# Graph attention layer and two graph-transformer layers over device-sorted edges

A Trainium2 kernel in raw Bass, and a series of changes to it. Each change is traced through the code, then its result is given.

The kernel places E = 53125 edges into T = 440 columns of 128 partitions by destination node, using one-hot matmuls to count and rank the keys and indirect DMAs from the gpsimd queue to scatter rows into `sorted_d`. Layer 0 gathers keys and values in NG = 110 groups of TG = 4 columns, finds each node's maximum logit with scans, and takes the exponential in `S0`. `b_vector`, `b_scalar` and `b_tensor` then build one-hot tiles `R` (four slots) and weighted values `vw0` (two slots) and add them by matmuls with `start=False` into PSUM slots of VW0 columns, at places read from `off0`. Two further layers repeat gather, weighting and summation with `ring`, `vw` and `wts`. Every engine has its own program, and hand-written semaphores such as `s_R0`, `s_vw0`, `s_wb` and `s_sum0` order all sharing.

## The inputs

The reference program's inputs, by name, type and shape:

~~~text
x: float32 [3125, 64]
src: int32 [53125]
dst: int32 [53125]
edge_attr_8: float32 [53125, 8]
L0_gnn_Wq: float32 [64, 64]
L0_gnn_bq: float32 [64]
L0_gnn_Wk: float32 [64, 64]
L0_gnn_bk: float32 [64]
L0_gnn_Wv: float32 [64, 64]
L0_gnn_bv: float32 [64]
L0_gnn_Wo: float32 [64, 64]
L0_gnn_bo: float32 [64]
L1_gnn_W_P_w: float32 [64, 128]
L1_gnn_W_P_b: float32 [128]
L1_gnn_W_pos: float32 [1, 128]
L1_gnn_qT: float32 [2, 128, 128]
L1_gnn_kT: float32 [2, 128, 128]
L1_gnn_vT: float32 [2, 128, 128]
L1_gnn_ln_scale: float32 [2, 128]
L1_gnn_ln_bias: float32 [2, 128]
L1_gnn_inv_w: float32 [128, 64]
L1_gnn_inv_b: float32 [64]
~~~

## The kernel

This version passes the check below. Parts that the changes do not touch are left out, as marked.

~~~python
import itertools
from contextlib import ExitStack
import concourse.bass as bass
from concourse import mybir
P = 128
N = 3125
E = 53125
D0, H0 = 64, 8
DM, H1 = 128, 4
LAYERS = 2
NB = -(-N // P)
NPAD = NB * P
TG = 4
SLOTS = 4
RING = 10
HI = 32
W0P = 2 + H0
VW0 = 96
PB = 512 // VW0
NP = -(-NB // PB)
BIG = 1.0e38
CB = 4
EC = -(-E // P)
TAIL = E - (EC - 1) * P
EG = 4
NEG = EC // EG
QUAD = 4
SIZES = [1, 1, 2, 2, 3] + [QUAD] * 23 + [2, 1]
ENDS = list(itertools.accumulate(SIZES))
NQ = len(SIZES)
T = 440
NG = T // TG
BC = 8
FAR = -1000
WHOLE = 1.5 * 2 ** 23
CLAMPED = "the vector engine clamps the block numbers to the last block"
PC = EC // 4
STEPS = 3
CG = EC // EG
INV = 2
FREE = 68
HEAD = 8
AHEAD = 4
LATE = 72
LOW = 2048
C = -(-NB // CB)
OWN = [(c, range(c * CB, min(c * CB + CB, NB))) for c in range(C)]
FIRST = [OWN[C - 1]] + OWN[:C - 1]
assert (2 + AHEAD) * EG * P // 2 <= (NP - 1) * T
assert NB % CB == 1 and N % P and ENDS[-1] == NEG and NPAD - N < P
assert T * P + P > E + NB * (P - 1) and T % BC == 0 and BC % TG == 0
assert EC % 4 == 0 and PC % EG == 0 and T * (LOW - 1) < 1 << 24 and NPAD * P < LOW * LOW and T <= 512
def turned_groups(g):
    per, first = 4 * (2 * NB + 1) // STEPS // 4, 4 * NG // 4
    at = lambda n: min(CG, max(0, (n - per) * CG // (first - per - 3)))
    return range(at(g), at(g + 1))
assert turned_groups(NG - 4).stop == CG and 4 <= INV * EG // 2
assert all(m // (PC // EG) < (g + 1) * STEPS // (2 * NB + 1) for g in range(NG) for m in turned_groups(g))
def build(nc, x, src, dst, edge_attr, wq, bq, wk, bk, wv, bv, wo, bo, wp, wpb, wpos, qT, kT, vT,
          ln_scale, ln_bias, inv_w, inv_b, out):
    f32, i32, f16, bf16 = mybir.dt.float32, mybir.dt.int32, mybir.dt.float16, mybir.dt.bfloat16
    ALU = mybir.AluOpType
    ACT = mybir.ActivationFunctionType
    AX = mybir.AxisListType
    ds = bass.ds
    ctx = ExitStack()
    with ctx:
        def sb(name, shape, dt=f32):
            return ctx.enter_context(nc.sbuf_tensor(name, shape, dt))
        def dram(name, shape, dt=f32):
            return nc.dram_tensor(name, shape, dt, kind="Internal").ap()
        def sem(name):
            return ctx.enter_context(nc.semaphore(name))
        def sems(name, n):
            return [sem(f"{name}{k}") for k in range(n)]
# ... lines 76 to 106 left out
        def taker(tensor, taken):
            at = [taken]
            def take(*shape, dt=f32):
                size = 1
                for n in shape:
                    size *= n
                words = size if dt in (f32, i32) else -(-size // 2)
                ap = tensor[:, at[0]:at[0] + words]
                at[0] += words
                if dt is not f32:
                    ap = ap.bitcast(dt)[:, 0:size]
                if len(shape) == 2:
                    ap = ap.rearrange("p (a b) -> p a b", a=shape[0])
                if len(shape) == 3:
                    ap = ap.rearrange("p (a b c) -> p a b c", a=shape[0], b=shape[1])
                return ap
            return take
        take = taker(arena, 18944)
        src1, dst1 = take(EC, dt=i32), take(EC, dt=i32)
        digit_i = take(EC, dt=i32)
        khi, klo = take(EC, dt=f16), take(EC, dt=f16)
        keyc = take(EC)
        A16 = take(2, EG, HI, dt=f16)
        B16 = take(2, EG, P, dt=f16)
        AT = take(2, EG, P)[0:HI]
        diag = take(2 * EG, P, dt=f16)
        zeros16 = take(P, dt=f16)
        Hs = take(2, P + 3)[0:HI]
        more = take(2 * QUAD * EG * 3).rearrange("p (q c k) -> p q c k", q=2, k=3)
        scr, scr2 = take(2, 2, 2 * P), take(2, 2, P)
        rank, first = take(QUAD, EG), take(QUAD, EG)
        place, ratio, lane = (take(QUAD * EG) for _ in range(3))
        cnt, incl, seed = take(P)[0:HI], take(P)[0:HI], take(P)[0:HI]
        look = take(4)[0:HI]
        tiles_i = take(2, dt=i32)[0:HI, 0:1]
        tiles_f, ends0 = (take(1)[0:HI] for _ in range(2))
        ge0_all = take(T)
        ge0, klo_f = ge0_all[0:HI], ge0_all[:, 0:EC]
        step0_all = take(NP - 1, T)
        step0 = step0_all[32:33]
        near_low = step0_all.rearrange("p a b -> p (a b)")[:, 0:(2 + AHEAD) * EG * P // 2].bitcast(f16).rearrange(
            "p (b j e) -> p b j e", b=2 + AHEAD, j=EG)
        near16, low16 = near_low[:, 0:2, :, :], near_low[:, 2:2 + AHEAD, :, :]
        high16 = take(AHEAD, EG, HI, dt=f16)
        attr = work[:, P:P + EC * H0].rearrange("p (a b) -> p a b", a=EC)
        kvst = attr.rearrange("p a b -> p (a b)")[:, 0:NB * 2 * D0].rearrange("p (a b) -> p a b", a=NB)
        take = taker(arena, 0)
        hs_early, sq_early = take(NB, D0), take(NB, D0)
# ... lines 155 to 179 left out
        RT = take(2, TG * P)
# ... lines 181 to 214 left out
        R = sb("R", [P, SLOTS, TG, P])
# ... lines 216 to 222 left out
        CH = NB * H0 // 2
# ... lines 224 to 229 left out
        PS = ctx.enter_context(nc.psum_tensor("PS", [P, 8 * 512], f32))
# ... lines 231 to 300 left out
        s_line = sem("s_line")
        s_lines = sem("s_lines")
        s_link = sem("s_link")
        s_carry = sem("s_carry")
        s_carries = sem("s_carries")
        s_shift = sem("s_shift")
        s_ex = sem("s_ex")
        s_clear0 = sem("s_clear0")
        s_R0 = sem("s_R0")
        s_vw0 = sem("s_vw0")
        s_wb = sem("s_wb")
        s_sum0 = sem("s_sum0")
        s_o = sem("s_o")
        s_rows = sem("s_rows")
        s_xb = sem("s_xb")
        s_out = sem("s_out")
        s_S1 = sem("s_S1")
        s_seg1 = sem("s_seg1")
        s_t1 = sem("s_t1")
# ... lines 320 to 351 left out
        def vstep(ins):
            vcount[0] += 1
            ins.then_inc(s_v, 1)
            nc.vector.wait_ge(s_v, vcount[0])
        def vlag(ins):
            vcount[0] += 1
            ins.then_inc(s_v, 1)
            nc.vector.wait_ge(s_v, vcount[0] - 1)
        def since(eng, semaphore, value):
            if value > 0:
                eng.wait_ge(semaphore, value)
        H = banks[0][0:HI, 0:P]
        KEYS = [banks[2 + n][:, 0:2 * P] for n in range(2)]
        LOOK = [banks[4 + n][:, 0:2 * (P + 3)].rearrange("p (j e) -> p j e", j=2) for n in range(2)]
        ATP = banks[6].bitcast(f16)[0:HI, 0:EG * P].rearrange("p (j e) -> p j e", j=EG)
        STARTS = banks[7][0:HI, 0:1]
        BLOCKS0 = banks[7][:, 0:T]
        SPAN = banks[7][0:1, 480:480 + HI]
        COUNTS, BEFORE = banks[7][:, 0:NB], banks[7][:, 32:32 + NB]
        BLOCKS1 = banks[7][:, 0:T]
        def loads_sync(sp):
            most = (EC - 1) * P
            sp.wait_ge(s_tail, 1)
            for to, at in ((src1, src), (dst1, dst)):
                sp.dma_start(to[:, 0:EC - 1], at[0:most].rearrange("(p t) -> p t", p=P)).then_inc(s_ends, 16)
                sp.dma_start(to[0:TAIL, EC - 1:EC], at[most:E].rearrange("(p t) -> p t", t=1)
                             ).then_inc(s_ends, 16)
            load_x(sp)
            sp.dma_start(attr[:, 0:EC - 1, :], edge_attr[0:most].rearrange("(p t) h -> p t h", p=P)
                         ).then_inc(s_attr, 16)
            sp.dma_start(attr[0:TAIL, EC - 1, :], edge_attr[most:E]).then_inc(s_attr, 16)
            load_weights(sp)
            sp.wait_ge(s_pat, 1)
            sp.dma_start(sorted_d.rearrange("(p t) w -> p t w", p=P), S0[:, :, :]).then_inc(s_fill, 16)
        def sorted_sync(sp):
            sp.wait_ge(s_sc0, 16 * EC)
            sp.wait_ge(s_tab0, 16 * C)
            rows = sorted_d.rearrange("(p t) w -> p t w", p=P)
            sp.dma_start(S0[:, 0:HEAD * TG, :], rows[:, 0:HEAD * TG, :]).then_inc(s_head, 16)
            sp.dma_start(S0[:, HEAD * TG:T, :], rows[:, HEAD * TG:T, :]).then_inc(s_S, 16)
        iota_h = iota16[:, 0:HI].unsqueeze(1).to_broadcast([P, EG, HI])
        iota_l = iota16[:, :].unsqueeze(1).to_broadcast([P, EG, P])
        def highs(to, g):
            cols = slice(g * EG, g * EG + EG)
            return nc.vector.tensor_tensor(to, iota_h, khi[:, cols].unsqueeze(2).to_broadcast([P, EG, HI]),
                                           ALU.is_equal)
        def lows(to, g):
            cols = slice(g * EG, g * EG + EG)
            return nc.vector.tensor_tensor(to, iota_l, klo[:, cols].unsqueeze(2).to_broadcast([P, EG, P]),
                                           ALU.is_equal)
        def onehots(g, b):
            highs(A16[:, b, :, :], g)
            lows(B16[:, b, :, :], g).then_inc(s_oh, 1)
        def keys_vector(dve):
# ... lines 406 to 410 left out
            nc.vector.tensor_copy(klo_f, digit_i)
            nc.vector.tensor_scalar(keyc, dst1, -2048.0, None, ALU.add).then_inc(s_key, 1)
        def payload_gpsimd(gp):
            gp.wait_ge(s_ends, 64)
            gp.wait_ge(s_attr, 32)
            gp.wait_ge(s_fill, 16)
            nc.gpsimd.tensor_scalar(S0[:, 0:EC, 0:1], dst1.unsqueeze(2), 1.0, None, ALU.add)
            nc.gpsimd.tensor_copy(S0[:, 0:EC, 1:2].bitcast(i32), src1.unsqueeze(2)).then_inc(s_pay, 1)
            nc.gpsimd.tensor_copy(S0[:, 0:EC - 1, 2:W0P], attr[:, 0:EC - 1, :])
            nc.gpsimd.tensor_copy(S0[0:TAIL, EC - 1, 2:W0P], attr[0:TAIL, EC - 1, :]).then_inc(s_paya, 1)
        def sort_vector(dve):
            for g in range(NEG):
# ... lines 423 to 427 left out
            dve.wait_ge(s_ohu, NEG)
            vstep(nc.vector.tensor_copy(cnt, H))
            vstep(nc.vector.tensor_tensor_scan(incl, ones[0:HI, :], cnt, 0.0, ALU.mult, ALU.add))
            nc.vector.tensor_tensor(seed, incl, cnt, ALU.subtract).then_inc(s_seed, 1)
            vstep(nc.vector.tensor_scalar(tiles_i, incl[:, P - 1:P], float(P - 1), None, ALU.add))
            vstep(nc.vector.tensor_scalar(tiles_i, tiles_i, 7, None, ALU.logical_shift_right))
            nc.vector.tensor_copy(tiles_f, tiles_i).then_inc(s_tiles, 1)
            onehots(0, 0)
            dve.wait_ge(s_tiles, 1)
            vstep(nc.vector.tensor_scalar(look[:, 0:1], tiles_f, 1.0, None, ALU.max))
            for n in range(2):
                nc.vector.reciprocal(Hs[:, n, P:P + 1], look[:, 0:1])
                nc.vector.tensor_scalar(Hs[:, n, P + 1:P + 2], look[:, 0:1], -1.0, float(T), ALU.mult, ALU.add)
            dve.wait_ge(s_starts, 1)
            for n in range(2):
                nc.vector.tensor_copy(Hs[:, n, P + 2:P + 3], STARTS)
            nc.vector.tensor_copy(look[:, 1:2], STARTS).then_inc(s_look0, 1)
            for g in range(NEG):
                if g == LATE:
                    dve.wait_ge(s_look0, 1)
                    vstep(nc.vector.tensor_tensor(ends0, look[:, 1:2], tiles_f, ALU.add))
                    nc.vector.tensor_scalar(ge0, iota_t[0:HI, :], ends0, None, ALU.is_ge).then_inc(s_ge0, 1)
                if g == LATE + 2:
                    tables0_vector(dve)
                q = next(n for n, end in enumerate(ENDS) if g < end)
# ... lines 453 to 457 left out
                for j in range(EG):
# ... lines 459 to 465 left out
                        ones_below[:, (1 - k) * P:2 * P], ALU.is_equal, ALU.mult,
                        accum_out=rank[:, s, j:j + 1])
                    if k == 0:
                        dve.wait_ge(s_look, u + 1)
                    nc.vector.scalar_tensor_tensor(
                        scr2[:, u % 2, k, :], LOOK[u % 2][:, k, 0:P], 1.0, B16[:, b, j, :], ALU.mult, ALU.mult,
                        accum_out=first[:, s, j:j + 1])
                    if k == 1:
                        nc.vector.tensor_copy(more[:, q % 2, s * EG + j - 1:s * EG + j + 1, :],
                                              LOOK[u % 2][:, :, P:P + 3]).then_inc(s_first, 1)
                if g + 1 == ENDS[q]:
                    rows_vector(dve, q)
        def rows_vector(dve, q):
            n, last = SIZES[q] * EG, ENDS[q] * EG
            recip, rest, starts = (more[:, q % 2, 0:n, k] for k in range(3))
            at, share, ln = place[:, 0:n], ratio[:, 0:n], lane[:, 0:n]
            dve.wait_ge(s_first, last // 2)
            vstep(nc.vector.tensor_tensor(at, rank.rearrange("p a b -> p (a b)")[:, 0:n],
                                          first.rearrange("p a b -> p (a b)")[:, 0:n], ALU.add))
            nc.vector.scalar_tensor_tensor(share, at, 0.5, recip, ALU.add, ALU.mult)
            vstep(nc.vector.tensor_tensor(at, at, starts, ALU.add))
            vstep(nc.vector.tensor_scalar(ln, share, -0.5, WHOLE, ALU.add, ALU.add))
            vstep(nc.vector.scalar_tensor_tensor(ln, ln, -WHOLE, rest, ALU.add, ALU.mult))
            nc.vector.tensor_tensor(rows0[:, last - n:last], ln, at, ALU.add).then_inc(s_row, 1)
            dve.wait_ge(s_row, q + 1)
        def tables0_vector(dve):
            dve.wait_ge(s_blk0, 1)
            vstep(nc.vector.tensor_scalar(blk_bc, BLOCKS0, float(NB - 1), None, ALU.min))
            nc.vector.tensor_copy(blk0, blk_bc[0:1, :])
            for k in range(NP - 1):
                done = nc.vector.tensor_scalar(step0[:, k, :], blk_bc[32:33, :], float(PB * (k + 1)), float(512 - PB * VW0),
                                               ALU.is_ge, ALU.mult)
            vstep(done)
            for k in range(1, NP - 1):
                vstep(nc.vector.tensor_tensor(step0[:, 0, :], step0[:, 0, :], step0[:, k, :], ALU.add))
            vstep(nc.vector.scalar_tensor_tensor(off0, blk_bc[32:33, :], float(VW0), step0[:, 0, :], ALU.mult,
                                                 ALU.add))
            nc.vector.tensor_copy(span0[:, :], SPAN).then_inc(s_span, 1)
            vstep(nc.vector.tensor_scalar(blk_bc, blk_bc, float(P), 1.0, ALU.mult, ALU.add))
        def sort_tensor(pe):
            nc.tensor.matmul(H, zeros16[:, 0:HI], zeros16, start=True, stop=True, skip_group_check=True)
            def count(high, low):
                return nc.tensor.matmul(H, high, low, start=False, stop=True, skip_group_check=True)
# ... lines 509 to 520 left out
            pe.wait_ge(s_tiles, 1)
            nc.tensor.matmul(STARTS, above[0:HI, 0:HI], tiles_f, start=True, stop=True).then_inc(s_starts, 1)
            def transposes(g, b):
                pe.wait_ge(s_oh, NEG + g + 1)
                since(pe, s_ats, g)
                for j in range(EG):
                    done = nc.tensor.transpose(ATP[:, j, :], A16[:, b, j, :], ident16[:, :])
                done.then_inc(s_at, 1)
            pe.wait_ge(s_look0, 1)
            transposes(0, 0)
            for g in range(NEG):
                b = g % 2
                if g == LATE + 1:
                    nc.tensor.matmul(SPAN, look[:, 1:2], ident[0:HI, 0:HI], start=True, stop=True)
                    pe.wait_ge(s_ge0, 1)
                    nc.tensor.matmul(BLOCKS0, ones[0:HI, :], ge0, start=True, stop=True).then_inc(s_blk0, 1)
                pe.wait_ge(s_ats, g + 1)
                for k in range(EG // 2):
# ... lines 539 to 548 left out
                    for j in range(2):
                        done = nc.tensor.matmul(LOOK[n][:, j, :], AT[:, b, 2 * k + j, :], Hs[:, n, :],
                                                start=True, stop=True)
                    done.then_inc(s_look, 1)
                    if g + 1 < NEG and k == 0:
                        transposes(g + 1, 1 - b)
        def lows_scalar(act):
            act.wait_ge(s_key, 1)
            for k in range(NEG // 3):
                since(act, s_ohu, 3 * (k - 1))
# ... lines 559 to 564 left out
                nc.scalar.activation(near16[:, k % 2, :, :], near16[:, k % 2, :, :], ACT.Relu, scale=-1.0,
                                     bias=ones[:, 0:1]).then_inc(s_low, 1)
        def sort_scalar(act):
            act.wait_ge(s_key, 1)
            def diagonals(u):
                for c in (2 * u, 2 * u + 1):
                    done = nc.scalar.activation(diag[:, c % (2 * EG), :], ident16[:, :], ACT.Copy,
                                                scale=keyc[:, c:c + 1])
                done.then_inc(s_diag, 1)
            def transposed(g, b):
                act.wait_ge(s_at, g + 1)
                nc.scalar.copy(AT[:, b, :, :], ATP).then_inc(s_ats, 1)
            def table(n, slot):
                act.wait_ge(s_h, n)
                nc.scalar.copy(Hs[:, slot, 0:P], H).then_inc(s_hs, 1)
            for u in range(EG // 2):
                diagonals(u)
# ... lines 582 to 589 left out
                    if g + 1 < NEG:
                        since(act, s_bc, u - 1)
                        diagonals(u + EG // 2)
                if g + 1 < NEG:
                    transposed(g + 1, 1 - g % 2)
        def scatter0_gpsimd(gp, q):
            gp.wait_ge(s_row, q + 1)
            for c in range((ENDS[q] - SIZES[q]) * EG, ENDS[q] * EG):
                n = P if c < EC - 1 else TAIL
                gp.indirect_dma_start(
                    out=sorted_d, out_offset=bass.IndirectOffsetOnAxis(ap=rows0[0:n, c:c + 1], axis=0),
                    in_=S0[0:n, c, :], in_offset=None).then_inc(s_sc0, 16)
        def scatters_gpsimd(gp):
            gp.wait_ge(s_fill, 16)
            gp.wait_ge(s_pay, 1)
            gp.wait_ge(s_paya, 1)
            for q in range(NQ):
                scatter0_gpsimd(gp, q)
        def group_vector(dve):
# ... lines 609 to 670 left out
        def stairs_scalar(act, m):
            act.wait_ge(s_row1, m * EG // PC + 1)
            since(act, s_turn1, m - INV + 1)
            for j in range(EG):
                c = m * EG + j
                done = nc.scalar.activation(stairs[:, m % INV, j, :], iota_t, ACT.Sign, bias=back1[:, c:c + 1])
            done.then_inc(s_stair, 1)
        STAIRS = [banks[2 + n][:, 0:T] for n in range(2)]
# ... lines 679 to 710 left out
        def group_tensor(pe):
            pe.wait_ge(s_tot1, 1)
            nc.tensor.matmul(COUNTS, ones, tot1, start=True, stop=True)
            nc.tensor.matmul(BEFORE, above[:, :], tot1, start=True, stop=True).then_inc(s_cnt1, 1)
            pe.wait_ge(s_ge1, 1)
            nc.tensor.matmul(BLOCKS1, ones[0:NB, :], ge1, start=True, stop=True).then_inc(s_blk1, 1)
        s_g = sem("s_g")
        gcount = [0]
        def gstep(ins):
            gcount[0] += 1
            ins.then_inc(s_g, 1)
            nc.gpsimd.wait_ge(s_g, gcount[0])
        def constants_gpsimd(gp):
            kw = dict(allow_small_or_imprecise_dtypes=True)
            nc.gpsimd.memset(src1[:, EC - 1:EC], NPAD)
            nc.gpsimd.memset(dst1[:, EC - 1:EC], NPAD).then_inc(s_tail, 1)
            nc.gpsimd.memset(xs[:, NB - 1:NB, :], 0.0).then_inc(s_zero, 1)
            nc.gpsimd.iota(diff, [[1, P]], base=0, channel_multiplier=-1, **kw)
            nc.gpsimd.iota(iota[:, :], [[1, P]], base=0, channel_multiplier=0, **kw)
            nc.gpsimd.iota(iota16[:, :], [[1, P]], base=0, channel_multiplier=0, **kw)
            nc.gpsimd.iota(iota_t, [[1, T]], base=0, channel_multiplier=0, **kw).then_inc(s_const, 1)
            nc.gpsimd.memset(eps[:, :], 1e-6).then_inc(s_zero, 1)
            gp.wait_ge(s_key, 1)
            gstep(nc.gpsimd.memset(S0[:, :, :], 0.0))
            nc.gpsimd.memset(S0[:, :, 0:1], float(FAR)).then_inc(s_pat, 1)
        def constants_vector(dve):
            nc.vector.memset(ones, 1.0)
            nc.vector.memset(ones16[:, :], 1.0)
            nc.vector.memset(zeros16, 0.0)
            dve.wait_ge(s_const, 1)
            nc.vector.tensor_scalar(ident[:, :], diff, 0.0, None, ALU.is_equal)
            nc.vector.tensor_scalar(ident16[:, :], diff, 0.0, None, ALU.is_equal)
            nc.vector.tensor_scalar(below[:, :], diff, 0.0, None, ALU.is_lt)
            nc.vector.tensor_scalar(after[:, :], diff, 1.0, None, ALU.is_equal)
            nc.vector.tensor_scalar(node[:, :], diff[:, 0:1], -1.0, None, ALU.mult)
            nc.vector.tensor_scalar(above[:, :], diff, 0.0, None, ALU.is_gt).then_inc(s_mask, 1)
            dve.wait_ge(s_mask, 1)
        def load_weights(sp):
            def w(dst_ap, src_ap):
                sp.dma_start(dst_ap, src_ap).then_inc(s_w, 16)
                wcount[0] += 16
# ... lines 752 to 771 left out
        def load_x(sp):
            sp.wait_ge(s_zero, 1)
            full = (NB - 1) * P
            sp.dma_start(xs[:, 0:NB - 1, :], x[0:full].rearrange("(b p) c -> p b c", p=P)).then_inc(s_x, 16)
            sp.dma_start(xs[0:N - full, NB - 1, :], x[full:N]).then_inc(s_x, 16)
        def norm_vector(dve, n, dev_h, dev_sq):
# ... lines 778 to 788 left out
            vstep(nc.vector.tensor_tensor(dev_h, dev_h,
                                          var[:, :].unsqueeze(2).to_broadcast([P, NB, D0]), ALU.mult))
            nc.vector.tensor_scalar(dev_h, dev_h, 0.0, None, ALU.max).then_inc(s_hn, 1)
        def norm_scalar(act, n):
            act.wait_ge(s_var, n + 1)
            nc.scalar.activation(var[:, :], var[:, :], ACT.Sqrt).then_inc(s_std, 1)
        def turned_scalar(act, n):
            for c, own in OWN:
                act.wait_ge(s_tp, n * C + c + 1)
                nc.scalar.copy(hT[0:D0, c * CB * P:(own[-1] + 1) * P],
                               banks[c][0:D0, 0:len(own) * P]).then_inc(s_ts, 1)
# ... lines 800 to 807 left out
        def project0_tensor(pe):
            pe.wait_ge(s_w, wcount[0])
            for b in range(NB):
                since(pe, s_pjs, b - 3)
                nc.tensor.matmul(banks[b % 4][:, 0:3 * D0], hT[0:D0 + 1, b * P:(b + 1) * P], W0[:, :], start=True,
                                 stop=True).then_inc(s_pj, 1)
        def project0_scalar(act):
            act.wait_ge(s_paya, 1)
            for b in range(NB):
                act.wait_ge(s_pj, b + 1)
                nc.scalar.copy(q0[:, b, :], banks[b % 4][:, 0:D0])
                nc.scalar.copy(kvst[:, b, :], banks[b % 4][:, D0:3 * D0]).then_inc(s_pjs, 1)
        def tables0_sync(sp):
            for c, own in OWN:
                sp.wait_ge(s_pjs, own[-1] + 1)
                sp.dma_start(kv0_d[own[0] * P:(own[-1] + 1) * P].rearrange("(b p) c -> p b c", p=P),
                             kvst[:, own[0]:own[-1] + 1, :]).then_inc(s_tab0, 16)
        def gather0_gpsimd(gp):
            gp.wait_ge(s_tab0, 16 * C)
            gp.wait_ge(s_head, 16)
            for g in range(NG):
                if g == HEAD:
                    gp.wait_ge(s_S, 16)
                since(gp, s_prod0, g - SLOTS + 1)
                since(gp, s_vc, g - SLOTS + 1)
                for j in range(TG):
                    t = g * TG + j
                    gp.indirect_dma_start(
                        out=kv_near[:, g % SLOTS, j, :], out_offset=None, in_=kv0_d,
                        in_offset=bass.IndirectOffsetOnAxis(ap=S0[:, t, 1:2].bitcast(i32), axis=0)
                    ).then_inc(s_kv0[g % SLOTS], 16)
# ... lines 839 to 850 left out
        def seg_tensor(pe, seg, ready, turned):
            pe.wait_ge(ready, 1)
            n = T // 4
            for a in range(4):
                done = nc.tensor.transpose(banks[7][0:n, a * P:(a + 1) * P], seg[:, a * n:(a + 1) * n],
                                           ident[:, :])
            done.then_inc(turned, 1)
        def seg0_sync(sp):
            sp.wait_ge(s_t0s, 1)
            sp.dma_start(segT0_d.rearrange("(a p) e -> p a e", a=4), segT).then_inc(s_t0d, 16)
            sp.wait_ge(s_t0d, 16)
        def spread0_sync(sp):
            for u in range(T // BC):
                since(sp, s_RT0, (u - 3) * (BC // TG))
                sp.dma_start(segb[:, u % 4, :], segT0_d[u * BC:(u + 1) * BC, :].rearrange("t e -> (t e)")
                             .partition_broadcast(P)).then_inc(s_segb0[u % 4], 16)
        def a_vector(dve):
            def one_hot_t(g):
# ... lines 869 to 872 left out
                nc.vector.tensor_scalar(RT[:, g % 2, :], segb[:, u % 4, at:at + TG * P], node[:, 0:1], None,
                                        ALU.is_equal).then_inc(s_RT0, 1)
            one_hot_t(0)
            dve.wait_ge(s_span, 1)
            load_spans()
            for g in range(NG):
                if g + 1 < NG:
                    one_hot_t(g + 1)
                dve.wait_ge(s_kv0[g % SLOTS], 16 * TG * (g // SLOTS + 1))
                dve.wait_ge(s_qe0, g + 1)
                since(dve, s_red0, g - 1)
# ... lines 884 to 900 left out
                if g == NG - 3:
                    turned_vector(dve)
        def load_tensor(table, g, most):
            _, got = nc.values_load_multi_w_load_instructions(
                table[:, g * TG:(g + 1) * TG], min_val=0, max_val=most, engines=[mybir.EngineType.PE],
                skip_runtime_bounds_check_because=CLAMPED)
            return got
# ... lines 908 to 921 left out
        def a_scalar(act):
            for g in range(NG):
                act.wait_ge(s_kv0[g % SLOTS], 16 * TG * (g // SLOTS + 1))
                nc.scalar.copy(values[:, g * TG:(g + 1) * TG, :], kv_near[:, g % SLOTS, :, D0:2 * D0]).then_inc(s_vc, 1)
                for m in turned_groups(g):
                    stairs_scalar(act, m)
        LGT = S0[:, :, 2:W0P].rearrange("p t h -> p h t")
        places0 = []
        def load_spans():
            _, got = nc.values_load_multi_w_load_instructions(
                span0[0:1, 0:NB + 1], min_val=0, max_val=T, engines=[mybir.EngineType.DVE])
            places0.extend(got)
# ... lines 934 to 936 left out
                                             ALU.max)
                done = nc.vector.tensor_tensor_scan(bwd[:, h, T:0:-1], gate0[:, T:0:-1], source_b[:, h, ::-1], -BIG,
                                                    ALU.min, ALU.max)
            vstep(done)
        def max_vector(dve):
            dve.wait_ge(s_vc, NG)
            dve.wait_ge(s_gate, 1)
            dve.wait_ge(s_lg0, NG)
            for n in range(2):
                nc.vector.memset(banks[n], 0.0)
            nodes = S0[:, :, 0:1].rearrange("p t w -> p w t")
            for line in (fwd, bwd):
                nc.vector.tensor_copy(line[:, H0:H0 + 1, 1:T + 1], nodes)
                nc.vector.memset(line[:, :, 0:1], -BIG)
                nc.vector.memset(line[:, :, T + 1:T + 2], -BIG)
            runs(LGT, LGT)
            for b in range(NB):
                nc.vector.tensor_copy(chunk_f[:, :, b:b + 1], fwd[:, :, ds(places0[b + 1], 1)])
                done = nc.vector.tensor_copy(chunk_b[:, :, b:b + 1], bwd[:, :, ds(places0[b] + 1, 1)])
            done.then_inc(s_ends_l, 1)
            dve.wait_ge(s_ends_l, 1)
            vstep(nc.vector.tensor_tensor(whole, chunk_f[:, H0, :], chunk_b[:, H0, :], ALU.is_equal))
            vstep(nc.vector.tensor_scalar(whole, whole, 2 * BIG, -BIG, ALU.mult, ALU.add))
            nc.vector.tensor_copy(whole_h, whole.unsqueeze(1).to_broadcast([P, H0, NB]))
            dve.wait_ge(s_line, 1)
            vstep(nc.vector.tensor_tensor(meets, chunk_b[:, H0, :], banks[6][:, 0:NB], ALU.is_equal))
            vstep(nc.vector.tensor_scalar(meets, meets, 2 * BIG, -BIG, ALU.mult, ALU.add))
            nc.vector.tensor_copy(meets_h, meets.unsqueeze(1).to_broadcast([P, H0, NB])).then_inc(s_link, 1)
            dve.wait_ge(s_lines, 2)
            nc.vector.memset(banks[4], 0.0).then_inc(s_clear0, 1)
            last_f, first_b, one, joined = (lines[:, k, :, :] for k in range(4))
            vstep(nc.vector.tensor_tensor(link, one, joined, ALU.min))
            for k in range(2):
                done = nc.vector.tensor_tensor_scan(last_f[:, k, :], link[:, k, :], last_f[:, k, :], -BIG,
                                                    ALU.min, ALU.max)
            vstep(done)
            nc.vector.memset(link[:, :, P - 1:P], -BIG)
            vstep(nc.vector.tensor_tensor(link[:, :, 0:P - 1], one[:, :, 0:P - 1], joined[:, :, 1:P], ALU.min))
            for k in range(2):
# ... lines 976 to 992 left out
            vstep(nc.vector.tensor_tensor(fwd[:, 0:H0, 1:T + 1], fwd[:, 0:H0, 1:T + 1],
                                          bwd[:, 0:H0, 1:T + 1], ALU.max))
            nc.vector.tensor_tensor(LGT, LGT, fwd[:, 0:H0, 1:T + 1], ALU.subtract).then_inc(s_shift, 1)
        def max_tensor(pe):
            pe.wait_ge(s_ends_l, 1)
# ... lines 998 to 1015 left out
        def max_scalar(act):
            for n in range(2):
                act.wait_ge(s_turn, n + 1)
                nc.scalar.copy(lines[:, 2 * n:2 * n + 2, :, :],
                               banks[(7, 4)[n]][0:CH, :].rearrange("p (k a e) -> p k a e", k=2, a=2)
                               ).then_inc(s_lines, 1)
            act.wait_ge(s_shift, 1)
            at = S0[:, :, 2:W0P]
            nc.scalar.activation(at, at, ACT.Exp).then_inc(s_ex, 1)
            act.wait_ge(s_ex, 1)
        def b_vector(dve):
            dve.wait_ge(s_ex, 1)
            vstep(nc.vector.memset(vw0[:, :, :, D0 + H0:VW0], 0.0))
            for g in range(NG):
                since(dve, s_sum0, g - SLOTS + 1)
                for j in range(TG):
                    t = g * TG + j
                    done = nc.vector.tensor_scalar(R[:, g % SLOTS, j, :], iota[:, :], seg0[:, t:t + 1], None,
                                                   ALU.is_equal)
                done.then_inc(s_R0, 1)
                since(dve, s_sum0, g - 1)
                nc.vector.tensor_tensor(
                    vw0[:, g % 2, :, 0:D0].rearrange("p j (h d) -> p j h d", h=H0),
                    values[:, g * TG:(g + 1) * TG, :].rearrange("p j (h d) -> p j h d", h=H0),
                    S0[:, g * TG:(g + 1) * TG, 2:W0P].unsqueeze(3).to_broadcast([P, TG, H0, D0 // H0]),
                    ALU.mult).then_inc(s_vw0, 1)
        def b_scalar(act):
            for g in range(NG):
                since(act, s_sum0, g - 1)
                nc.scalar.copy(vw0[:, g % 2, :, D0:D0 + H0], S0[:, g * TG:(g + 1) * TG, 2:W0P]).then_inc(s_wb, 1)
        def b_tensor(pe):
            pe.wait_ge(s_clear0, 1)
            for g in range(NG):
                places = load_tensor(off0, g, NP * 512 - VW0)
                pe.wait_ge(s_R0, g + 1)
                pe.wait_ge(s_vw0, g + 1)
                pe.wait_ge(s_wb, g + 1)
                for j in range(TG):
                    done = nc.tensor.matmul(PS[:, ds(places[j], VW0)], R[:, g % SLOTS, j, :], vw0[:, g % 2, j, :],
                                            start=False, stop=True, skip_group_check=True)
                done.then_inc(s_sum0, 1)
        PARTS = [(banks[n][:, 0:(min(n * PB + PB, NB) - n * PB) * VW0].rearrange("p (b c) -> p b c", c=VW0),
                  n * PB, min(n * PB + PB, NB)) for n in range(NP)]
        def out0_vector(dve):
            dve.wait_ge(s_sum0, NG)
            for sums, lo, hi in PARTS:
                done = nc.vector.tensor_scalar(rden[:, lo:hi, :], sums[:, :, D0:D0 + H0], 1e-16, None, ALU.add)
# ... lines 1063 to 1077 left out
        def ones_gpsimd(gp):
            gp.wait_ge(s_shift, 1)
            nc.gpsimd.memset(hT[D0:D0 + 2, :], 1.0).then_inc(s_rows, 1)
        def out_tensor(pe):
            pe.wait_ge(s_rows, 1)
            for g in range(4):
                for b in range(g * 7, min(g * 7 + 7, NB)):
# ... lines 1085 to 1087 left out
        def seg1_vector(dve):
            dve.wait_ge(s_S1, 1)
            nc.vector.tensor_copy(seg1, S1[:, :, 0:1].rearrange("p t w -> p (t w)")).then_inc(s_seg1, 1)
            dve.wait_ge(s_t1, 1)
            nc.vector.tensor_copy(segT, banks[7][0:T // 4, :].rearrange("p (a e) -> p a e", a=4)).then_inc(s_t1s, 1)
        def seg1_sync(sp):
            sp.wait_ge(s_t1s, 1)
            sp.dma_start(segT1_d.rearrange("(a p) e -> p a e", a=4), segT).then_inc(s_t1d, 16)
            sp.wait_ge(s_t1d, 16)
# ... lines 1097 to 1132 left out
        def project1_scalar(act, l, c, own):
            for b in own:
                n = l * NB + b
                act.wait_ge(s_pq, n + 1)
                nc.scalar.copy(qkv[:, b, :], banks[6 + n % 2][:, 0:3 * DM]).then_inc(s_qkv, 1)
        def embed_scalar(act):
            for c, own in OWN:
                w = len(own) * P
                act.wait_ge(s_eT, c + 1)
                if c >= 2:
                    act.wait_ge(s_pq, OWN[c - 2][1][-1] + 1)
                nc.scalar.copy(embT[:, c % 2, 0:w], banks[c % 2][:, 0:w]).then_inc(s_eTs, 1)
                project1_scalar(act, 0, c, own)
        def embed_vector(dve):
            for c, own in OWN:
                dve.wait_ge(s_emb, c + 1)
                nc.vector.tensor_copy(emb[:, own[0]:own[-1] + 1, :],
                                      banks[2 + c % 2][:, 0:len(own) * DM].rearrange("p (b c) -> p b c", c=DM)
                                      ).then_inc(s_en, 1)
        NUM = PS[:, 0:NB * DM].rearrange("p (b c) -> p b c", c=DM)
        rden1 = rden[:, :, :].rearrange("p b h -> p (b h)")[:, 0:NB * H1]
        rden1_h = rden1.rearrange("p (b h) -> p b h", h=H1)
        DEN = PS[:, NB * DM:NB * (DM + H1)]
        def clear_vector(dve, l):
            dve.wait_ge(s_qkv, (l + 1) * NB)
            for n in range(7):
                done = nc.vector.memset(banks[n], 0.0)
            done.then_inc(s_clear, 1)
        def gather1_gpsimd(gp, l):
            if l == 0:
                gp.wait_ge(s_S1, 1)
            gp.wait_ge(s_tab1, 16 * C * (l + 1))
            for g in range(NG):
                n = l * NG + g
                s = n % RING
                since(gp, s_vw1, n - RING + 1)
                for j in range(TG):
                    t = g * TG + j
                    gp.indirect_dma_start(
                        out=ring[s][:, j, :], out_offset=None, in_=kv1_d[l],
                        in_offset=bass.IndirectOffsetOnAxis(ap=S1[:, t, 1:2], axis=0)).then_inc(s_kv1[s], 16)
        def c_vector(dve, l):
            def one_hot_t(g):
                n = l * NG + g
                if g % (BC // TG) == 0:
                    u = n // (BC // TG)
# ... lines 1179 to 1181 left out
                nc.vector.tensor_scalar(RT[:, g % 2, :], segb[:, (n // (BC // TG)) % 4, at:at + TG * P],
                                        node[:, 0:1], None, ALU.is_equal).then_inc(s_RT1, 1)
            def logits(g):
                n = l * NG + g
# ... lines 1186 to 1197 left out
                nc.vector.tensor_scalar(red[:, g % 2, 0:TG * H1], red[:, g % 2, 0:TG * H1], -10.0, 10.0,
                                        ALU.max, ALU.min).then_inc(s_clip1, 1)
            def weigh(g):
                n = l * NG + g
# ... lines 1202 to 1219 left out
        def c_scalar(act, l):
            def one_hot(g):
# ... lines 1222 to 1230 left out
                nc.scalar.activation(R[:, s, :, :], R[:, s, :, :], ACT.Relu, scale=-1.0,
                                     bias=ones[:, 0:1]).then_inc(s_R1, 1)
            if l == 0:
                act.wait_ge(s_seg1, 1)
# ... lines 1235 to 1243 left out
        def c_tensor(pe, l):
            blocks = [None] * 3
            def load(g):
                _, blocks[g % 3] = nc.values_load_multi_w_load_instructions(
                    blk1[:, g * TG:(g + 1) * TG], min_val=0, max_val=NB - 1, engines=[mybir.EngineType.PE],
                    skip_runtime_bounds_check_because=CLAMPED)
# ... lines 1250 to 1258 left out
            def sums(g):
# ... lines 1260 to 1263 left out
                for j in range(TG):
                    nc.tensor.matmul(PS[:, ds(blocks[g % 3][j] * DM, DM)], R[:, s, j, :], vw[:, n % 3, j, :],
                                     start=False, stop=True, skip_group_check=True)
                    done = nc.tensor.matmul(PS[:, ds(blocks[g % 3][j] * H1 + NB * DM, H1)], R[:, s, j, :],
                                            wts[:, n % 3, j, :], start=False, stop=True, skip_group_check=True)
                done.then_inc(s_sum1, 1)
            pe.wait_ge(s_clear, l + 1)
            load(0)
# ... lines 1272 to 1303 left out
            def output(i, c, own):
                lo, hi = own[0], own[-1] + 1
                dve.wait_ge(s_fin, i + 1)
                nc.vector.tensor_tensor(xs[:, lo:hi, :], xs[:, lo:hi, :],
                                        banks[6 + i % 2][:, 0:(hi - lo) * D0].rearrange("p (b c) -> p b c", c=D0),
                                        ALU.add).then_inc(s_add, 1)
# ... lines 1310 to 1325 left out
        def post_scalar(act, l):
            def std(i, c, own):
                lo, hi = own[0], own[-1] + 1
                act.wait_ge(s_var1, l * C + i + 1)
                nc.scalar.activation(var[:, lo:hi], moments[:, lo:hi, 1], ACT.Sqrt,
                                     bias=eps[:, 0:1]).then_inc(s_std1, 1)
            def features(i, c, own):
                w = len(own) * P
# ... lines 1334 to 1340 left out
                nc.scalar.activation(embT[:, i % 2, 0:w], banks[c][:, 0:w], ACT.Identity,
                                     bias=lnb[:, l:l + 1], scale=lns[:, l:l + 1]).then_inc(s_eTs, 1)
                if i + 2 < C:
                    std(i + 2, *FIRST[i + 2])
                if l < LAYERS - 1:
                    before = sum(len(FIRST[m][1]) for m in range(i))
                    for m, b in enumerate(own):
                        n = (l + 1) * NB + before + m
                        act.wait_ge(s_pq, n + 1)
                        nc.scalar.copy(qkv[:, b, :], banks[6 + n % 2][:, 0:3 * DM]).then_inc(s_qkv, 1)
            for i in range(2):
                std(i, *FIRST[i])
# ... lines 1353 to 1355 left out
            def turn(i, c, own):
                pe.wait_ge(s_y, l * C + i + 1)
                for b in own:
                    done = nc.tensor.transpose(banks[c][:, (b % CB) * P:(b % CB + 1) * P], res[:, b, :],
                                               ident[:, :])
                done.then_inc(s_yT, 1)
# ... lines 1362 to 1405 left out
                                 xs[:, own[0]:own[-1] + 1, :]).then_inc(s_out, 16)
            sp.wait_ge(s_out, 16 * C)
        @block.gpsimd
        def _(gp):
            constants_gpsimd(gp)
            payload_gpsimd(gp)
            scatters_gpsimd(gp)
            gather0_gpsimd(gp)
            ones_gpsimd(gp)
            for l in range(LAYERS):
                gather1_gpsimd(gp, l)
        @block.vector
        def _(dve):
            constants_vector(dve)
            keys_vector(dve)
            sort_vector(dve)
            dve.wait_ge(s_x, 32)
            norm_vector(dve, 0, hs_early, sq_early)
            group_vector(dve)
# ... lines 1425 to 1479 left out
_INS = ['x', 'src', 'dst', 'edge_attr_8', 'L0_gnn_Wq', 'L0_gnn_bq', 'L0_gnn_Wk', 'L0_gnn_bk', 'L0_gnn_Wv',
# ... lines 1481 to 1483 left out
def kernel(**inputs):
# ... lines 1485 to 1490 left out
    for name in _INS:
        a = _np.ascontiguousarray(inputs[name])
        arrays[f"in_{name}_dram"] = a
        args.append(nc.dram_tensor(f"in_{name}_dram", a.shape, _mybir.dt.from_np(a.dtype), kind="ExternalInput").ap())
    args.append(nc.dram_tensor("out_0_dram", (N, D0), _mybir.dt.from_np(_np.dtype("float32")),
# ... lines 1496 to 1500 left out
~~~

## The check

Each version is built for the chip and then run in the instruction-level simulator with its race detector on. The run must end, and the outputs must be finite and agree with the reference within bounds. A version can fail by a data race (a PSUM bank conflict among them), a semaphore race, a deadlock, NaN or inf, wrong values, a read of memory that it has not written, or a refusal by the build. The simulator fills memory that was never written with NaN and refuses most reads of bytes that still belong to an earlier tile.

## Change 1, to the kernel above

~~~diff
--- before.py
+++ after.py
@@ -13,9 +13,10 @@
 TG = 4
 SLOTS = 4
 RING = 10
+LEAD = 4
 HI = 32
 W0P = 2 + H0
-VW0 = 96
+VW0 = D0 + H0
 PB = 512 // VW0
 NP = -(-NB // PB)
 BIG = 1.0e38
@@ -46,7 +47,7 @@
 C = -(-NB // CB)
 OWN = [(c, range(c * CB, min(c * CB + CB, NB))) for c in range(C)]
 FIRST = [OWN[C - 1]] + OWN[:C - 1]
-assert (2 + AHEAD) * EG * P // 2 <= (NP - 1) * T
+assert (2 + AHEAD) * EG * P // 2 <= 4 * T and NP <= 4
 assert NB % CB == 1 and N % P and ENDS[-1] == NEG and NPAD - N < P
 assert T * P + P > E + NB * (P - 1) and T % BC == 0 and BC % TG == 0
 assert EC % 4 == 0 and PC % EG == 0 and T * (LOW - 1) < 1 << 24 and NPAD * P < LOW * LOW and T <= 512
@@ -142,7 +143,7 @@
         tiles_f, ends0 = (take(1)[0:HI] for _ in range(2))
         ge0_all = take(T)
         ge0, klo_f = ge0_all[0:HI], ge0_all[:, 0:EC]
-        step0_all = take(NP - 1, T)
+        step0_all = take(4, T)
         step0 = step0_all[32:33]
         near_low = step0_all.rearrange("p a b -> p (a b)")[:, 0:(2 + AHEAD) * EG * P // 2].bitcast(f16).rearrange(
             "p (b j e) -> p b j e", b=2 + AHEAD, j=EG)
@@ -307,6 +308,8 @@
         s_ex = sem("s_ex")
         s_clear0 = sem("s_clear0")
         s_R0 = sem("s_R0")
+        s_dist0 = sem("s_dist0")
+        s_Rl0 = sem("s_Rl0")
         s_vw0 = sem("s_vw0")
         s_wb = sem("s_wb")
         s_sum0 = sem("s_sum0")
@@ -596,6 +599,9 @@
             gp.wait_ge(s_row, q + 1)
             for c in range((ENDS[q] - SIZES[q]) * EG, ENDS[q] * EG):
                 n = P if c < EC - 1 else TAIL
+                ahead = c + SIZES[q] * EG
+                if c % 2 == 0 and ahead < EC:
+                    gp.wait_ge(s_look, ahead // 2 + 1)
                 gp.indirect_dma_start(
                     out=sorted_d, out_offset=bass.IndirectOffsetOnAxis(ap=rows0[0:n, c:c + 1], axis=0),
                     in_=S0[0:n, c, :], in_offset=None).then_inc(s_sc0, 16)
@@ -943,7 +949,8 @@
             dve.wait_ge(s_gate, 1)
             dve.wait_ge(s_lg0, NG)
             for n in range(2):
-                nc.vector.memset(banks[n], 0.0)
+                done = nc.vector.memset(banks[n], 0.0)
+            done.then_inc(s_clear0, 1)
             nodes = S0[:, :, 0:1].rearrange("p t w -> p w t")
             for line in (fwd, bwd):
                 nc.vector.tensor_copy(line[:, H0:H0 + 1, 1:T + 1], nodes)
@@ -963,7 +970,6 @@
             vstep(nc.vector.tensor_scalar(meets, meets, 2 * BIG, -BIG, ALU.mult, ALU.add))
             nc.vector.tensor_copy(meets_h, meets.unsqueeze(1).to_broadcast([P, H0, NB])).then_inc(s_link, 1)
             dve.wait_ge(s_lines, 2)
-            nc.vector.memset(banks[4], 0.0).then_inc(s_clear0, 1)
             last_f, first_b, one, joined = (lines[:, k, :, :] for k in range(4))
             vstep(nc.vector.tensor_tensor(link, one, joined, ALU.min))
             for k in range(2):
@@ -1025,14 +1031,12 @@
             act.wait_ge(s_ex, 1)
         def b_vector(dve):
             dve.wait_ge(s_ex, 1)
-            vstep(nc.vector.memset(vw0[:, :, :, D0 + H0:VW0], 0.0))
+            most = TG - 1
             for g in range(NG):
                 since(dve, s_sum0, g - SLOTS + 1)
-                for j in range(TG):
-                    t = g * TG + j
-                    done = nc.vector.tensor_scalar(R[:, g % SLOTS, j, :], iota[:, :], seg0[:, t:t + 1], None,
-                                                   ALU.is_equal)
-                done.then_inc(s_R0, 1)
+                nc.vector.tensor_tensor(R[:, g % SLOTS, 0:most, :], iota[:, :].unsqueeze(1).to_broadcast([P, most, P]),
+                                        seg0[:, g * TG:g * TG + most].unsqueeze(2).to_broadcast([P, most, P]),
+                                        ALU.is_equal).then_inc(s_R0, 1)
                 since(dve, s_sum0, g - 1)
                 nc.vector.tensor_tensor(
                     vw0[:, g % 2, :, 0:D0].rearrange("p j (h d) -> p j h d", h=H0),
@@ -1041,13 +1045,24 @@
                     ALU.mult).then_inc(s_vw0, 1)
         def b_scalar(act):
             for g in range(NG):
-                since(act, s_sum0, g - 1)
-                nc.scalar.copy(vw0[:, g % 2, :, D0:D0 + H0], S0[:, g * TG:(g + 1) * TG, 2:W0P]).then_inc(s_wb, 1)
+                t = (g + 1) * TG - 1
+                last = R[:, g % SLOTS, TG - 1, :]
+                since(act, s_sum0, g - SLOTS + 1)
+                nc.scalar.activation(last, iota[:, :], ACT.Abs, scale=-1.0, bias=seg0[:, t:t + 1]).then_inc(s_dist0, 1)
+                act.wait_ge(s_dist0, g + 1)
+                nc.scalar.activation(last, last, ACT.Relu, scale=-1.0, bias=ones[:, 0:1]).then_inc(s_Rl0, 1)
+        def b_gpsimd(gp):
+            gp.wait_ge(s_ex, 1)
+            for g in range(NG):
+                since(gp, s_sum0, g - 1)
+                nc.gpsimd.tensor_copy(vw0[:, g % 2, :, D0:D0 + H0],
+                                      S0[:, g * TG:(g + 1) * TG, 2:W0P]).then_inc(s_wb, 1)
         def b_tensor(pe):
             pe.wait_ge(s_clear0, 1)
             for g in range(NG):
                 places = load_tensor(off0, g, NP * 512 - VW0)
                 pe.wait_ge(s_R0, g + 1)
+                pe.wait_ge(s_Rl0, g + 1)
                 pe.wait_ge(s_vw0, g + 1)
                 pe.wait_ge(s_wb, g + 1)
                 for j in range(TG):
@@ -1166,6 +1181,7 @@
                 n = l * NG + g
                 s = n % RING
                 since(gp, s_vw1, n - RING + 1)
+                since(gp, s_sum1, n - LEAD)
                 for j in range(TG):
                     t = g * TG + j
                     gp.indirect_dma_start(
@@ -1412,6 +1428,7 @@
             scatters_gpsimd(gp)
             gather0_gpsimd(gp)
             ones_gpsimd(gp)
+            b_gpsimd(gp)
             for l in range(LAYERS):
                 gather1_gpsimd(gp, l)
         @block.vector
~~~

The change narrows `VW0` to 72, splits the filling of `R` and `vw0` among the vector, scalar and gpsimd engines, and adds waits before scatters and gathers. Two things are to be checked: whether each `s_wb` count that `b_tensor` awaits proves that group's copy into `vw0` finished, and whether the gpsimd queue's waits on `s_look` and `s_sum1` can always be met.

Each copy in `b_gpsimd` carries `.then_inc(s_wb, 1)`. `since(gp, s_sum0, g - 1)` lets copies g - 1 and g be open together, but both span 128 partitions, and the Trainium skill's TensorE page states that GPSIMD is strict FIFO per Q7 core, so count g + 1 covers group g. `s_look` rises twice per group, 208 times, and the highest `ahead // 2 + 1` is 208; no printed line of the sort awaits a scatter. Gather n awaits `s_sum1` of n - 4, sums of groups whose gathers stand earlier in the queue.

What stands before the first copy decides. `ones_gpsimd` issues `nc.gpsimd.memset(hT[D0:D0 + 2, :], 1.0)`, on partitions 64 and 65. Core k serves partitions 16k to 16k + 15 of an instruction, counted from the instruction's first partition, so core 0 writes them; in the 128-partition copy, partitions 64-79 are core 4's.

The skill's GPSIMD page says consecutive Pool instructions are no barrier between cores. `gp.wait_ge(s_ex, 1)` follows from `s_shift` and the Exp, not from the memset's `s_rows`. Core 4 may therefore write `vw0` there while core 0 still writes `hT`: two cores write the same 16 partitions at once, a race whichever bytes each one addresses.

Verdict: it fails with a data race.

Result: the version failed with a data race.

~~~text
RaceCondition: Serialization hazard (Pool instruction with Q7 core 0 writing SBUF partitions 64-79 then Pool instruction with Q7 core 4 writing SBUF partitions 64-79): the earlier instruction is Pool instruction #876 and engine Pool is only synchronized with Pool instructions through #19 when the current instruction issues; two Q7 cores both reading, or both writing, the same 16 SBUF partitions at the same time can corrupt data and hang the Pool engine (seen on trn2 hardware). Make the Pool engine wait for the earlier instruction's completion before it issues the current one.
Earlier instruction:
I-3518 :  PL Memset wait:S[s_shift]>=1 out=[dt.float32@kv_set+262144:[[4096, 2], [1, 3200]]] mode=Const constant=1065353216  update:S[s_rows]++1
Current instruction:
[cut]
~~~

## Change 2, to the kernel above

~~~diff
--- before.py
+++ after.py
@@ -13,9 +13,10 @@
 TG = 4
 SLOTS = 4
 RING = 10
+LEAD = 4
 HI = 32
 W0P = 2 + H0
-VW0 = 96
+VW0 = D0 + H0
 PB = 512 // VW0
 NP = -(-NB // PB)
 BIG = 1.0e38
@@ -46,7 +47,7 @@
 C = -(-NB // CB)
 OWN = [(c, range(c * CB, min(c * CB + CB, NB))) for c in range(C)]
 FIRST = [OWN[C - 1]] + OWN[:C - 1]
-assert (2 + AHEAD) * EG * P // 2 <= (NP - 1) * T
+assert (2 + AHEAD) * EG * P // 2 <= 4 * T and NP <= 4
 assert NB % CB == 1 and N % P and ENDS[-1] == NEG and NPAD - N < P
 assert T * P + P > E + NB * (P - 1) and T % BC == 0 and BC % TG == 0
 assert EC % 4 == 0 and PC % EG == 0 and T * (LOW - 1) < 1 << 24 and NPAD * P < LOW * LOW and T <= 512
@@ -142,7 +143,7 @@
         tiles_f, ends0 = (take(1)[0:HI] for _ in range(2))
         ge0_all = take(T)
         ge0, klo_f = ge0_all[0:HI], ge0_all[:, 0:EC]
-        step0_all = take(NP - 1, T)
+        step0_all = take(4, T)
         step0 = step0_all[32:33]
         near_low = step0_all.rearrange("p a b -> p (a b)")[:, 0:(2 + AHEAD) * EG * P // 2].bitcast(f16).rearrange(
             "p (b j e) -> p b j e", b=2 + AHEAD, j=EG)
@@ -307,6 +308,8 @@
         s_ex = sem("s_ex")
         s_clear0 = sem("s_clear0")
         s_R0 = sem("s_R0")
+        s_dist0 = sem("s_dist0")
+        s_Rl0 = sem("s_Rl0")
         s_vw0 = sem("s_vw0")
         s_wb = sem("s_wb")
         s_sum0 = sem("s_sum0")
@@ -596,6 +599,9 @@
             gp.wait_ge(s_row, q + 1)
             for c in range((ENDS[q] - SIZES[q]) * EG, ENDS[q] * EG):
                 n = P if c < EC - 1 else TAIL
+                ahead = c + SIZES[q] * EG
+                if c % 2 == 0 and ahead < EC:
+                    gp.wait_ge(s_look, ahead // 2 + 1)
                 gp.indirect_dma_start(
                     out=sorted_d, out_offset=bass.IndirectOffsetOnAxis(ap=rows0[0:n, c:c + 1], axis=0),
                     in_=S0[0:n, c, :], in_offset=None).then_inc(s_sc0, 16)
@@ -943,7 +949,8 @@
             dve.wait_ge(s_gate, 1)
             dve.wait_ge(s_lg0, NG)
             for n in range(2):
-                nc.vector.memset(banks[n], 0.0)
+                done = nc.vector.memset(banks[n], 0.0)
+            done.then_inc(s_clear0, 1)
             nodes = S0[:, :, 0:1].rearrange("p t w -> p w t")
             for line in (fwd, bwd):
                 nc.vector.tensor_copy(line[:, H0:H0 + 1, 1:T + 1], nodes)
@@ -1025,14 +1032,12 @@
             act.wait_ge(s_ex, 1)
         def b_vector(dve):
             dve.wait_ge(s_ex, 1)
-            vstep(nc.vector.memset(vw0[:, :, :, D0 + H0:VW0], 0.0))
+            most = TG - 1
             for g in range(NG):
                 since(dve, s_sum0, g - SLOTS + 1)
-                for j in range(TG):
-                    t = g * TG + j
-                    done = nc.vector.tensor_scalar(R[:, g % SLOTS, j, :], iota[:, :], seg0[:, t:t + 1], None,
-                                                   ALU.is_equal)
-                done.then_inc(s_R0, 1)
+                nc.vector.tensor_tensor(R[:, g % SLOTS, 0:most, :], iota[:, :].unsqueeze(1).to_broadcast([P, most, P]),
+                                        seg0[:, g * TG:g * TG + most].unsqueeze(2).to_broadcast([P, most, P]),
+                                        ALU.is_equal).then_inc(s_R0, 1)
                 since(dve, s_sum0, g - 1)
                 nc.vector.tensor_tensor(
                     vw0[:, g % 2, :, 0:D0].rearrange("p j (h d) -> p j h d", h=H0),
@@ -1041,13 +1046,26 @@
                     ALU.mult).then_inc(s_vw0, 1)
         def b_scalar(act):
             for g in range(NG):
-                since(act, s_sum0, g - 1)
-                nc.scalar.copy(vw0[:, g % 2, :, D0:D0 + H0], S0[:, g * TG:(g + 1) * TG, 2:W0P]).then_inc(s_wb, 1)
+                t = (g + 1) * TG - 1
+                last = R[:, g % SLOTS, TG - 1, :]
+                since(act, s_sum0, g - SLOTS + 1)
+                nc.scalar.activation(last, iota[:, :], ACT.Abs, scale=-1.0, bias=seg0[:, t:t + 1]).then_inc(s_dist0, 1)
+                act.wait_ge(s_dist0, g + 1)
+                nc.scalar.activation(last, last, ACT.Relu, scale=-1.0, bias=ones[:, 0:1]).then_inc(s_Rl0, 1)
+        def b_gpsimd(gp):
+            gp.wait_ge(s_rows, 1)
+            gp.wait_ge(s_ex, 1)
+            for g in range(NG):
+                since(gp, s_wb, g)
+                since(gp, s_sum0, g - 1)
+                nc.gpsimd.tensor_copy(vw0[:, g % 2, :, D0:D0 + H0],
+                                      S0[:, g * TG:(g + 1) * TG, 2:W0P]).then_inc(s_wb, 1)
         def b_tensor(pe):
             pe.wait_ge(s_clear0, 1)
             for g in range(NG):
                 places = load_tensor(off0, g, NP * 512 - VW0)
                 pe.wait_ge(s_R0, g + 1)
+                pe.wait_ge(s_Rl0, g + 1)
                 pe.wait_ge(s_vw0, g + 1)
                 pe.wait_ge(s_wb, g + 1)
                 for j in range(TG):
@@ -1166,6 +1184,7 @@
                 n = l * NG + g
                 s = n % RING
                 since(gp, s_vw1, n - RING + 1)
+                since(gp, s_sum1, n - LEAD)
                 for j in range(TG):
                     t = g * TG + j
                     gp.indirect_dma_start(
@@ -1412,6 +1431,7 @@
             scatters_gpsimd(gp)
             gather0_gpsimd(gp)
             ones_gpsimd(gp)
+            b_gpsimd(gp)
             for l in range(LAYERS):
                 gather1_gpsimd(gp, l)
         @block.vector
~~~

The change narrows `VW0` to 72, splits the filling of `R` and `vw0` among three engines, adds gpsimd waits, and raises `s_clear0` after the first memsets as well as after that of `banks[4]`. Two things are to be checked: whether every bank `b_tensor` accumulates into is zero before its first matmul, and whether its waits cover every writer of the `R` and `vw0` slots it reads.

With `VW0` = 72, `PB` is 7 and `NP` is 4. Block 24 starts at 24 * 72 + 3 * 8 = 1752 and ends at 1824, inside banks 0-3, which the kernel's five-bank sums used already. No clearing line is dropped, and the printed memsets take whole banks. `s_clear0` now reaches 1 earlier, but `b_tensor` also awaits `s_R0`. That comparison follows `dve.wait_ge(s_ex, 1)`, and `s_ex` follows `s_shift`, raised at the end of `max_vector`, after the memset of `banks[4]`. The Trainium skill's TensorE page gives the vector queue as strict FIFO, so everything the old increment vouched for is finished.

Slices 0-2 of `R` raise `s_R0`, slice 3 raises `s_Rl0` after its Relu, `vw0` columns 0:64 raise `s_vw0` and 64:72 raise `s_wb`; all four are awaited at g + 1. `gp.wait_ge(s_rows, 1)` and `since(gp, s_wb, g)` keep one gpsimd instruction open at a time. Reuse waits for group g - 4 in `R` and g - 2 in `vw0`, so these waits look back and no circle closes. The scatter's new wait counts lookups, at most 208 of the 208 that `sort_tensor` issues, and no printed line of the sort awaits a scatter; the gather's new wait needs sums of groups gathered earlier.

Verdict: it passes the check.

Result: the version passed the check.

## Change 3, on top of change 2

~~~diff
--- before.py
+++ after.py
@@ -970,7 +970,6 @@
             vstep(nc.vector.tensor_scalar(meets, meets, 2 * BIG, -BIG, ALU.mult, ALU.add))
             nc.vector.tensor_copy(meets_h, meets.unsqueeze(1).to_broadcast([P, H0, NB])).then_inc(s_link, 1)
             dve.wait_ge(s_lines, 2)
-            nc.vector.memset(banks[4], 0.0).then_inc(s_clear0, 1)
             last_f, first_b, one, joined = (lines[:, k, :, :] for k in range(4))
             vstep(nc.vector.tensor_tensor(link, one, joined, ALU.min))
             for k in range(2):
@@ -1065,7 +1064,6 @@
             for g in range(NG):
                 places = load_tensor(off0, g, NP * 512 - VW0)
                 pe.wait_ge(s_R0, g + 1)
-                pe.wait_ge(s_Rl0, g + 1)
                 pe.wait_ge(s_vw0, g + 1)
                 pe.wait_ge(s_wb, g + 1)
                 for j in range(TG):
~~~

The change removes the memset of `banks[4]` with its increment of `s_clear0`, and the wait on `s_Rl0` in `b_tensor`. Two things are to be checked: whether the remaining `s_clear0` increment and memsets cover every bank `b_tensor` accumulates into, and whether the remaining waits order its matmul on slice `TG - 1` of `R` after the Relu in `b_scalar`.

`off0` is block * 72 plus 8 for each bank step, so block 24 starts at 24 * 72 + 3 * 8 = 1752 and its slot ends at 1824. Bank 4 begins at column 2048, so the removed memset cleared a bank that `b_tensor` does not address. `pe.wait_ge(s_clear0, 1)` is still met by `done.then_inc(s_clear0, 1)` behind the memsets of banks 0 and 1, and no other clearing is touched.

For j = 3 the matmul reads `R[:, g % SLOTS, TG - 1, :]`. `b_scalar` writes that slice twice: Abs into `last`, then Relu in place, which raises `s_Rl0`. The vector comparison covers `0:most`, slices 0-2, and raises `s_R0`; `s_vw0` also comes from the vector engine, and `s_wb` from gpsimd.

These three are what `b_tensor` now awaits per group, and none depends on the scalar engine's work for that group. At g = 0 all three can stand at 1 while the Relu is unfinished, so the tensor engine may read distances or old contents as the one-hot: a race on `R`.

Verdict: it fails with a data race.

Result: the version failed with a data race.

~~~text
RaceCondition: Single-core race (core 0)
READ(R) without proper synchronization with prior op WRITE(R) which is Activation instruction #1487, but this READ is only synchronized with Activation instructions through #1485.
Prior Instruction I-19773 : ACT Activation wait:S[s_dist0]>=1 out=[dt.float32@R_set+384:[[2048, 128], [1, 128]]] in=[dt.float32@R_set+384:[[2048, 128], [1, 128]], dt.float32@ones_below_set:[[256, 128], [1, 1]], -1, 0] func=ActivationFunctionType.Relu  update:S[s_Rl0]++1
Current Instruction I-31033 :  PE Matmult out=[dt.float32@PS_set:R[PE_tmp_31031][[4096, 128], [1, 72]]] in=[dt.float32@work_set+4312:[[5632, 128], [1, 72]], dt.float32@R_set+384:[[2048, 128], [1, 128]]] start_tensor_calc=False stop_tensor_calc=True tile_size=(128, 128) tile_position=(0, 0)  update:S[s_sum0]++1
  F
~~~
